# A change to a kernel

A Trainium2 kernel in Tile for eight cores. Each change is traced through the code before it is run; then its result is given, and at the end why.

## The inputs

From the reference program:

~~~python
kernel_name = 'mk_macaron_d2_jaxref_r8_83d8ac'
~~~

The reference program's inputs, by name, type and shape, before any split over the cores:

~~~text
L0_attn_x: bfloat16 [16, 512, 128]
L0_attn_Wq: bfloat16 [128, 128]
L0_attn_bq: bfloat16 [128]
L0_attn_Wk: bfloat16 [128, 128]
L0_attn_bk: bfloat16 [128]
L0_attn_Wv: bfloat16 [128, 128]
L0_attn_bv: bfloat16 [128]
L0_attn_Wo: bfloat16 [128, 128]
L0_attn_bo: bfloat16 [128]
L0_ffn_router_w: bfloat16 [128, 8]
L0_ffn_w1: bfloat16 [8, 128, 256]
L0_ffn_w3: bfloat16 [8, 128, 256]
L0_ffn_w2: bfloat16 [8, 256, 128]
L1_attn_ln_w: bfloat16 [128]
L1_attn_ln_b: bfloat16 [128]
L1_attn_W_qkv: bfloat16 [128, 384]
L1_attn_b_qkv: bfloat16 [384]
L1_attn_W_proj: bfloat16 [128, 128]
L1_attn_b_proj: bfloat16 [128]
L1_ffn_Wg: bfloat16 [128, 8]
L1_ffn_bg: bfloat16 [8]
L1_ffn_W1: bfloat16 [8, 128, 512]
L1_ffn_b1: bfloat16 [8, 512]
L1_ffn_W2: bfloat16 [8, 512, 128]
L1_ffn_b2: bfloat16 [8, 128]
~~~

## The kernel

This version passes the check below. Parts that the changes do not touch are left out, as marked.

~~~python
import concourse.bass as bass
import concourse.tile as tile
from concourse import mybir
BF = mybir.dt.bfloat16
HF = mybir.dt.float16
F32 = mybir.dt.float32
AF = mybir.ActivationFunctionType
OP = mybir.AluOpType
AX = mybir.AxisListType
P = 128
NB = 2
NT = 4
T = 512
E = 8
EPS = 1e-5
SCALE = 1.0 / (8.0 ** 0.5)
SHIFT1 = 30.0
SAFE = (1e18, 1e33)
LAGS = (0.5, 0.0, 0.3, 0.3)
URGENT = 40.0
def input_shard_spec():
    return {"L0_attn_x": (("core_a", "core_b", "hbm"), None, None)}
LAT = {"PE": 0.20, "ACT": 0.13, "DVE": 0.13, "POOL": 0.13, "SP": 2.0}
PSUM_BASE = {"mm": 0, "y": 4, "misc": 6}
class Buf:
    def __init__(self, tag=None, ap=None, shape=None, dt=None):
        self.tag, self.ap, self.shape, self.dt = tag, ap, shape, dt
        self.writers, self.readers, self.users = [], [], 0
        self.slot = None
    def __getitem__(self, k):
        return self.ap[k]
class Op:
    __slots__ = ("eng", "dur", "fn", "deps", "succ", "bufs", "prio", "left", "bias", "ready", "end", "idx", "lag", "tile")
class Graph:
    def __init__(self):
        self.ops = []
        self.bias = 0.0
    def op(self, eng, dur, fn, r=(), w=(), rw=(), after=(), lag=0.0, tile=None):
        o = Op()
        o.tile = tile
        o.lag = lag
        o.eng, o.dur, o.fn, o.bias, o.idx = eng, dur, fn, self.bias, len(self.ops)
        o.succ, o.ready, o.end = [], 0.0, None
        deps = set(after)
        for b in r:
            deps.update(b.writers)
            b.readers.append(o)
        for b in rw:
            deps.update(b.writers)
            deps.update(b.readers)
            b.writers, b.readers = [o], []
        for b in w:
            b.writers.append(o)
        o.bufs = list(dict.fromkeys(list(r) + list(w) + list(rw)))
        for b in o.bufs:
            b.users += 1
        o.deps = deps
        for d in deps:
            d.succ.append(o)
        o.left = len(deps)
        self.ops.append(o)
        return o
    def schedule(self, slots, alloc):
        for o in reversed(self.ops):
            o.prio = o.dur + max((s.prio - s.bias + (LAT.get(o.eng, 0.0) if s.eng != o.eng else 0.0) for s in o.succ), default=0.0)
            o.prio += o.bias
        free = {}
        state = {t: [0.0] * n for t, n in slots.items()}
        cand = [o for o in self.ops if o.left == 0]
        order, tiling = [], None
        def pick(b, taken=()):
            st = [None if (b.tag, i) in taken else t for i, t in enumerate(state[b.tag])]
            if b.shape == "pair":
                fit = [(max(st[i], st[i + 1]), i) for i in (0, 2) if st[i] is not None and st[i + 1] is not None]
            else:
                fit = [(t, i) for i, t in enumerate(st) if t is not None]
            return min(fit) if fit else None
        while cand:
            best = {}
            for o in cand:
                t = max(free.get(o.eng, 0.0), o.ready)
                ok, taken = True, set()
                for b in o.bufs:
                    if b.tag is not None and b.slot is None:
                        p = pick(b, taken)
                        if p is None:
                            ok = False
                            break
                        taken.add((b.tag, p[1]))
                        t = max(t, p[0])
                if not ok:
                    continue
                k = best.get(o.eng)
                if k is None or (t + 0.03 < k[0]) or (t <= k[0] + 0.03 and o.prio > k[1].prio):
                    best[o.eng] = (t, o)
            assert best, [(o.eng, o.prio, [b.tag for b in o.bufs]) for o in cand]
            t, o = min(best.values(), key=lambda x: (x[0], -x[1].prio))
            cand.remove(o)
            for b in o.bufs:
                if b.tag is not None and b.slot is None:
                    b.slot = pick(b)[1]
                    state[b.tag][b.slot] = None
                    if b.shape == "pair":
                        state[b.tag][b.slot + 1] = None
            o.end = t + o.dur
            if o.eng == "PE" and o.tile != tiling:
                o.end += 0.12
                tiling = o.tile
            free[o.eng] = o.end
            order.append((t, len(order), o))
            for b in o.bufs:
                b.users -= 1
                if b.users == 0 and b.tag is not None:
                    e = o.end + LAT.get(o.eng, 0.0)
                    state[b.tag][b.slot] = e
                    if b.shape == "pair":
                        state[b.tag][b.slot + 1] = e
            for s in o.succ:
                s.left -= 1
                s.ready = max(s.ready, o.end + s.lag + (LAT.get(o.eng, 0.0) if s.eng != o.eng or o.eng == "DVE" else 0.0))
                if s.left == 0:
                    cand.append(s)
        assert len(order) == len(self.ops), "operations left over"
        for t, _, o in sorted(order, key=lambda x: x[:2]):
            for b in o.bufs:
                if b.ap is None:
                    alloc(b)
            if o.fn is not None:
                o.fn()
        return max(o.end for o in self.ops)
def kernel(tc, ins, outs):
    nc = tc.nc
    V, S, G, PE, SY = nc.vector, nc.scalar, nc.gpsimd, nc.tensor, nc.sync
    ET = mybir.EngineType
    from contextlib import ExitStack
    ctx = ExitStack()
    with ctx:
        cp = ctx.enter_context(tc.sbuf_pool(name="consts", bufs=1))
        ps = ctx.enter_context(tc.psum_pool(name="ps", bufs=1))
        gr = Graph()
        slots = {"mm": 4, "y": 2, "misc": 2}
        sb = {}
        def tag(name, n, shape, dt):
            sb[name] = [cp.tile(shape, dt, name="%s_%d" % (name, i)) for i in range(n)]
            slots[name] = n
        for name, n, shape, dt in (
            ("st", 3, [P, NT, 6], F32), ("mv", 4, [P, NT, 2], F32), ("ve", 3, [P, NT], F32), ("rstd", 4, [P, NT], F32),
            ("nb", 3, [P, NT], F32), ("xn", 2, [P, NT, P], HF), ("xT", 4, [P, T], HF),
            ("l", 3, [P, NT, E], F32), ("m8", 3, [P, NT, E], F32), ("d", 3, [P, NT, E], F32), ("th", 3, [P, NT, E], F32),
            ("msk", 3, [P, NT, E], F32), ("den", 3, [P, NT, E], F32), ("ex", 3, [P, NT, E], F32),
            ("em", 3, [P, NT, E], F32), ("s2", 3, [P, NT], F32), ("s8", 3, [P, NT], F32), ("r2", 3, [P, NT], F32), ("wd", 3, [P, NT], F32),
            ("comb", 4, [P, NT, E], F32), ("cb", 3, [P, NT, E], HF), ("cT", 3, [P, T], HF),
            ("cbc", 8, [P, T], HF), ("xw", 10, [P, T], HF), ("sg", 10, [P, T], HF), ("h", 5, [P, T], HF),
            ("h1", 5, [P, 2, T], HF), ("QT", 2, [P, 8, T], HF), ("KT", 2, [P, T], HF), ("qa", 2, [P, T], HF),
            ("p0", 5, [P, 4, 2, 160], BF), ("p1", 5, [P, 4, T], BF), ("r", 2, [P, T], F32), ("o", 2, [P, T], F32),
            ("oT", 2, [P, T], HF), ("z", 3, [P, P], F32), ("zc", 2, [P, T], F32), ("junk", 1, [P, T], F32), ("tot", 2, [P, 2], F32), ("Vz", 2, [P, NT * 4, 160], HF),
        ):
            tag(name, n, shape, dt)
        uid = [0]
        def alloc(b):
            if b.tag in PSUM_BASE:
                shape = [P, 2, T] if b.shape == "pair" else b.shape
                key = "%s%d_%s_%s" % (b.tag, b.slot, "x".join(map(str, shape)), "h" if b.dt == HF else "b" if b.dt == BF else "f")
                b.ap = ps.tile(shape, b.dt or F32, name=key, tag=key, offset=2048 * (PSUM_BASE[b.tag] + b.slot))
            elif b.tag is not None:
                b.ap = sb[b.tag][b.slot]
        def sbuf(t):
            return Buf(t)
        def psum(t, shape, dt=F32):
            return Buf(t, shape=shape, dt=dt)
        def const(name, shape, dt):
            return Buf(None, cp.tile(shape, dt, name=name))
        def op(eng, dur, fn, **kw):
            return gr.op(eng, dur, fn, **kw)
        xb = [const("xb%d" % b, [P, NT, P], BF) for b in range(NB)]
        rw = const("rw", [P, E], BF)
        w1 = [const("w1%d" % i, [P, n, 256], BF) for i, n in enumerate((2, 6))]
        w3 = [const("w3%d" % i, [P, n, 256], BF) for i, n in enumerate((2, 6))]
        w2 = [const("w2%d" % i, [P, n, 2, P], BF) for i, n in enumerate((2, 6))]
        wraw = const("wraw", [P, 4, P], BF)
        bcols = const("bcols", [P, 6], BF)
        wqkv1 = const("wqkv1", [P, 3 * P], BF)
        wproj1 = const("wproj1", [P, P], BF)
        bob = const("bob", [P, 2, P], BF)
        b2 = const("b2", [P, P], BF)
        wgx = const("wgx", [P, E], BF)
        wgb = const("wgb", [P, E], BF)
        big = cp.tile([P, E * (1024 + 16)], BF, name="big")
        W1x = Buf(None, big[:, 0:E * 512].rearrange("p (e f) -> p e f", e=E))
        W1b = Buf(None, big[:, E * 512:E * 1024].rearrange("p (e f) -> p e f", e=E))
        W2 = const("W2", [P, E, 4, P], BF)
        def arrives(t, *bufs):
            op("DMA%d" % uid[0], t, None, w=bufs)
            uid[0] += 1
        def ldx(b):
            SY.dma_start(out=xb[b][:], in_=ins["L0_attn_x"][b].rearrange("(p t) h -> p t h", t=NT))
        ldx(0)
        SY.dma_start(out=rw[:], in_=ins["L0_ffn_router_w"][:, :])
        for i, (a, z) in enumerate(((0, 2), (2, 8))):
            SY.dma_start(out=w1[i][:], in_=ins["L0_ffn_w1"][a:z].rearrange("e h f -> h e f"))
            SY.dma_start(out=w3[i][:], in_=ins["L0_ffn_w3"][a:z].rearrange("e h f -> h e f"))
            SY.dma_start(out=w2[i][:], in_=ins["L0_ffn_w2"][a:z].rearrange("e (f c) h -> f e c h", f=P))
            if i == 0:
                ldx(1)
        for i, n in enumerate(("Wq", "Wk", "Wv", "Wo")):
            SY.dma_start(out=wraw[:, i, :], in_=ins["L0_attn_" + n][:, :])
        colsrc = [ins["L0_attn_bq"], ins["L0_attn_bv"],
                  ins["L1_attn_b_qkv"][0:128], ins["L1_attn_b_qkv"][256:384],
                  ins["L1_attn_ln_w"], ins["L1_attn_ln_b"]]
        with nc.allow_non_contiguous_dma(reason="bias columns"):
            for i, s_ in enumerate(colsrc):
                SY.dma_start(out=bcols[:, i:i + 1], in_=s_.rearrange("(p o) -> p o", o=1))
        SY.dma_start(out=bob[:, 0, :], in_=ins["L0_attn_bo"][:].partition_broadcast(P))
        SY.dma_start(out=bob[:, 1, :], in_=ins["L1_attn_b_proj"][:].partition_broadcast(P))
        SY.dma_start(out=wqkv1[:], in_=ins["L1_attn_W_qkv"][:, :])
        SY.dma_start(out=wproj1[:], in_=ins["L1_attn_W_proj"][:, :])
        arrives(2.4, xb[0])
# ... lines 218 to 225 left out
        mhalf = cp.tile([P, 8], F32, name="mhalf")
        G.memset(mhalf[:], -0.5)
        ident = cp.tile([P, P], BF, name="ident")
# ... lines 229 to 231 left out
        identh = cp.tile([P, P], HF, name="identh")
# ... lines 233 to 244 left out
        warm = cp.tile([P, T], BF, name="warm")
        V.memset(warm[:], 0.0)
        wps = ps.tile([P, T], F32, name="wps", tag="wps", offset=2048 * (PSUM_BASE["misc"] + 1))
# ... lines 248 to 255 left out
        def fill(dur, fn, *bufs):
            op("POOL", dur, fn, w=bufs, after=rst)
        for t_ in sb["Vz"]:
            S.activation(t_[:].rearrange("p a b -> p (a b)"), warm[:, 0:1].to_broadcast([P, NT * 4 * 160]), AF.Copy)
        def make_sel():
            G.affine_select(out=sel[:], in_=sel[:], compare_op=OP.not_equal, fill=1.0, base=0,
                            pattern=[[-1, E], [0, P]], channel_multiplier=1)
        def make_ones():
            G.memset(onesz[:], 0.0)
            G.memset(onesz[:].rearrange("p (s w) -> p s w", w=40)[:, :, 0:8], 1.0)
        def make_mask():
            G.memset(mask[:], 1.0)
            G.affine_select(out=mask[:], in_=mask[:], compare_op=OP.is_ge, fill=0.0, base=0,
                            pattern=[[1, 160]], channel_multiplier=-1)
            G.affine_select(out=mask[:], in_=mask[:], compare_op=OP.is_ge, fill=0.0, base=31,
                            pattern=[[-1, 160]], channel_multiplier=1)
# ... lines 272 to 275 left out
        pay = [cp.tile([P, w], BF, name="pay%d" % i) for i, w in enumerate(width)]
# ... lines 277 to 279 left out
        okr = cp.tile([P, 1], HF, name="okr")
        okf = cp.tile([P, 1], F32, name="okf")
        flag = cp.tile([1, 1], mybir.dt.int32, name="flag")
        R = {n: sb[n][0] for n in ("st", "mv", "ve", "xn", "xT", "l", "m8", "d", "msk", "ex", "em", "s2", "s8", "cb", "comb",
# ... lines 284 to 287 left out
        def redo(b):
            x = xs[b]
            nA, nB = [0], [0]
            def bank(i, shape, dt=F32):
                key = "redo%d_%s_%s" % (i, "x".join(map(str, shape)), "h" if dt == HF else "f")
                return ps.tile(shape, dt, name=key, tag=key, offset=2048 * (PSUM_BASE["misc"] + i))
# ... lines 294 to 318 left out
            def gates(wr, eps):
# ... lines 320 to 327 left out
                V.tensor_tensor(R["msk"][:], l[:], m8[:, :, 1:2].to_broadcast([P, NT, E]), OP.is_ge)
                S.activation(ex[:], d[:], AF.Exp)
                V.tensor_tensor(em[:], ex[:], R["msk"][:], OP.mult)
                V.tensor_reduce(s2[:], em[:], AX.X, OP.add)
# ... lines 332 to 381 left out
            def attn(L, wq, wk_, wv, wo):
# ... lines 383 to 403 left out
                for hd in range(16):
                    r = slice(32 * (hd // 4), 32 * (hd // 4) + 32)
                    for qt in range(NT):
# ... lines 407 to 414 left out
                        V.tensor_reduce(mx[:], sc[:], AX.X, OP.max)
                        V.tensor_scalar(mx[:], mx[:], -SCALE, None, OP.mult)
                        S.activation(p[:], sc[:], AF.Exp, bias=mx[:], scale=SCALE, accum_out=R["ve"][:, 0:1])
                        V.reciprocal(R["ve"][:, 0:1], R["ve"][:, 0:1])
                        V.tensor_scalar(p[:], p[:], R["ve"][:, 0:1], None, OP.mult)
# ... lines 420 to 462 left out
        def mm1(out, lhsT, rhs, start=True, stop=True, **kw):
            PE.matmul(out, lhsT, rhs, start=start, stop=stop, **kw)
        rst = []
        def urgent(f):
            def g(*a, **k):
                gr.bias, old = URGENT, gr.bias
                r = f(*a, **k)
                gr.bias = old
                return r
            return g
# ... lines 473 to 475 left out
            def f():
                for t in range(NT):
                    V.bn_stats(st[:, t, :], x[:, t, :])
            op("DVE", 0.81, f, r=[x], w=[st])
            def f():
                for t in range(NT):
                    V.bn_aggr(mv[:, t, :], st[:, t, :])
                V.tensor_scalar(ve[:], mv[:, :, 1], EPS, None, OP.add)
# ... lines 484 to 504 left out
            def f():
                for t in range(NT):
                    PE.transpose(tp[:, t, :], xn[:, t, :], identh[:])
            op("PE", 0.30, f, r=[xn], w=[tp])
            def f():
                o, i = (xT[:].rearrange("h (p t) -> h t p", t=NT), tp[:]) if natural else \
                    (xT[:], tp[:].rearrange("p t q -> p (t q)"))
                if act:
                    S.activation(o, i, AF.Copy)
                else:
                    V.tensor_copy(o, i)
            op("ACT" if act else "DVE", 0.48 if act else 0.6 if natural else 0.33, f, r=[tp], w=[xT])
            return xT
        def transposed(cb, cT):
            ctp = psum("misc", [E, NT, P], HF)
            def f():
                for t in range(NT):
                    PE.transpose(ctp[:, t, :], cb[:, t, :], identh[:])
            op("PE", 0.30, f, r=[cb], w=[ctp])
            op("DVE", 0.33, lambda: V.tensor_copy(cT[0:E, :], ctp[:].rearrange("p t q -> p (t q)")), r=[ctp], w=[cT])
        @urgent
        def route2(xT, wr, exp):
            lp = psum("misc", [P, NT, E])
            m8, dm, th, k1, k2, wl, wd, cb, cT = (sbuf(n) for n in ("m8", "s2", "s8", "msk", "em", "r2", "wd", "cb", "cT"))
            def f():
                for t in range(NT):
                    mm1(lp[:, t, :], xT[:, t * P:(t + 1) * P], wr[:])
            op("PE", 0.1, f, r=[xT, wr], w=[lp])
            def f():
                for t in range(NT):
                    V.max(m8[:, t, :], lp[:, t, :])
                V.tensor_tensor(dm[:], m8[:, :, 1], m8[:, :, 0], OP.subtract)
            op("DVE", 0.5, f, r=[lp], w=[m8, dm])
            ae = op("ACT", 0.12, lambda: S.activation(th[:], dm[:], AF.Exp) if exp else
                    S.activation(th[:], dm[:], AF.Tanh, scale=0.5), r=[dm], w=[th])
            def f():
                V.tensor_tensor(k1[:], lp[:], m8[:, :, 0:1].to_broadcast([P, NT, E]), OP.is_ge)
                V.tensor_tensor(k2[:], lp[:], m8[:, :, 1:2].to_broadcast([P, NT, E]), OP.is_ge)
            op("DVE", 0.2, f, r=[lp, m8], w=[k1, k2])
            def f():
                if exp:
                    V.tensor_scalar(wl[:], th[:], 1.0, None, OP.add)
                    V.reciprocal(wd[:], wl[:])
                    V.tensor_scalar(wl[:], wd[:], -0.5, 0.5, OP.mult, OP.add)
                    V.tensor_scalar(wd[:], wd[:], -0.5, None, OP.add)
                else:
                    V.tensor_scalar(wl[:], th[:], 0.25, 0.25, OP.mult, OP.add)
                    V.tensor_scalar(wd[:], th[:], -0.5, None, OP.mult)
            op("DVE", 0.6 if exp else 0.15, f, r=[th], w=[wl, wd])
            def f():
                V.tensor_tensor(k2[:], k2[:], wl[:].unsqueeze(2).to_broadcast([P, NT, E]), OP.mult)
                V.tensor_tensor(k1[:], k1[:], wd[:].unsqueeze(2).to_broadcast([P, NT, E]), OP.mult)
                V.tensor_tensor(cb[:], k1[:], k2[:], OP.add)
# ... lines 558 to 561 left out
        def route(xT, wr, eps):
# ... lines 563 to 565 left out
            def f():
                for t in range(NT):
                    mm1(lp[:, t, :], xT[:, t * P:(t + 1) * P], wr[:])
            op("PE", 0.1, f, r=[xT, wr], w=[lp])
            def f():
                V.tensor_copy(l[:], lp[:])
                for t in range(NT):
                    V.max(m8[:, t, :], l[:, t, :])
            op("DVE", 0.55, f, r=[lp], w=[l, m8])
            def f():
                V.tensor_tensor(d[:], l[:], m8[:, :, 0:1].to_broadcast([P, NT, E]), OP.subtract)
                V.tensor_tensor(msk[:], l[:], m8[:, :, 1:2].to_broadcast([P, NT, E]), OP.is_ge)
            op("DVE", 0.2, f, r=[l, m8], w=[d, msk])
            op("ACT", 0.12, lambda: S.activation(th[:], d[:], AF.Tanh, scale=0.5), r=[d], w=[th])
            def f():
                V.tensor_scalar(den[:], th[:], -1.0, 1.0, OP.mult, OP.add)
                V.reciprocal(den[:], den[:])
            op("DVE", 0.5, f, r=[th], w=[den])
            def f():
                V.scalar_tensor_tensor(ex[:], th[:], 1.0, den[:], OP.add, OP.mult)
                V.tensor_tensor(em[:], ex[:], msk[:], OP.mult)
                V.tensor_reduce(s2[:], em[:], AX.X, OP.add)
                if eps:
                    V.tensor_reduce(s8[:], ex[:], AX.X, OP.add)
                    V.scalar_tensor_tensor(s2[:], s8[:], eps, s2[:], OP.mult, OP.add)
            op("DVE", 1.0 if eps else 0.6, f, r=[msk, th, den], w=[em, s2, ex] + ([s8] if eps else []))
            def f():
                V.reciprocal(r2[:], s2[:])
                V.scalar_tensor_tensor(comb[:], em[:], 0.5, r2[:].unsqueeze(2).to_broadcast([P, NT, E]),
                                       OP.mult, OP.mult)
                V.tensor_copy(cb[:], comb[:])
# ... lines 597 to 606 left out
                    op("DVE", 0.33, lambda: V.tensor_tensor(xw[:], cbc[:], xT[:], OP.mult), r=[cbc, xT], w=[xw])
                else:
                    op("POOL", 1.11, lambda: G.tensor_tensor(xw[:], cbc[:], xT[:], OP.mult), r=[cbc, xT], w=[xw])
                return xw
            bc = psum("misc", [P, T])
            op("PE", 0.27, lambda: mm1(bc[:], sel[:, e, :], cT[:]), r=[sel, cT], w=[bc], after=after)
            if e < 2:
                op("DVE", 0.6, lambda: V.tensor_tensor(xw[:], bc[:], xT[:], OP.mult), r=[bc, xT], w=[xw])
            else:
                cbc = sbuf("cbc")
                op("ACT", 0.48, lambda: S.activation(cbc[:], bc[:], AF.Copy), r=[bc], w=[cbc])
                op("POOL", 1.11, lambda: G.tensor_tensor(xw[:], cbc[:], xT[:], OP.mult), r=[cbc, xT], w=[xw])
            return xw
        def wsel(w, e):
            return (w[0], e) if e < 2 else (w[1], e - 2)
        drams = []
        def ffn0_head(x, act, exp):
            mv, rs = stats(x)
            xT = normT(x, mv, rs, act=act)
            cT, early = route2(xT, rw, exp)
            return xT, cT, early
        def ffn0(x, xout, act, tab):
            xT, cT, _ = ffn0_head(x, act, False)
            if not act:
                wb = psum("y", [P, T])
                for i in range(16):
                    op("PE", 0.22, lambda: mm1(wb[:], warm[:, 0:P], warm[:]), w=[wb], after=xT.writers)
            return ffn0_body(x, xout, tab, xT, cT, E, 2 if act else 9)
        def ffn0_body(x, xout, tab, xT, cT, near=2, ahead=2):
            cD = None
            if near < E:
                cD = Buf(None, nc.dram_tensor("gates%d" % len(drams), [E, T], HF))
                drams.append(cD)
                op("SP", 0.3, lambda: SY.dma_start(out=cD[:, :], in_=cT[0:E, :]), r=[cT], w=[cD])
            y = psum("y", [P, NT, P])
            n = [0]
            acts, gs, us, ds = [], [], [], []
            for e in range(E):
                xw = gate(xT, cT, cD, e, ds[2 * e - 12:2 * e - 11] if e >= 6 else [], near)
                (a1, e_), (a3, _), (a2, _) = wsel(w1, e), wsel(w3, e), wsel(w2, e)
                for fc in range(2):
                    g, u, sg, h = psum("mm", [P, T]), psum("mm", [P, T]), sbuf("sg"), sbuf("h")
                    gs.append(op("PE", 0.27, lambda a1=a1, e_=e_, fc=fc, g=g: mm1(
                        g[:], a1[:, e_].rearrange("h (f c) -> h c f", c=2)[:, fc, :], xT[:]), r=[a1, xT], w=[g],
                        after=gs[-1:] + us[-ahead:1 - ahead] + tab[1]))
                    acts.append(op("ACT", 0.48, lambda g=g, sg=sg: S.activation(sg[:], g[:], AF.Silu), r=[g], w=[sg],
                                   after=tab[0]))
                    us.append(op("PE", 0.27, lambda a3=a3, e_=e_, fc=fc, u=u, xw=xw: mm1(
                        u[:], a3[:, e_].rearrange("h (f c) -> h c f", c=2)[:, fc, :], xw[:]), r=[a3, xw], w=[u],
                        after=us[-1:]))
                    op("DVE", 0.6, lambda u=u, sg=sg, h=h: V.tensor_tensor(h[:], u[:], sg[:], OP.mult), r=[u, sg], w=[h])
                    def down(a2=a2, e_=e_, fc=fc, h=h):
                        for t in range(NT):
                            mm1(y[:, t, :], h[:, t * P:(t + 1) * P], a2[:, e_, fc, :],
                                start=n[0] == 0, stop=n[0] >= 4 * (2 * E - 1), skip_group_check=True)
                            n[0] += 1
                    ds.append(op("PE", 0.27, down, r=[h, a2], w=[y], after=ds[-1:], lag=LAGS[2]))
            op("DVE", 0.6, lambda: V.tensor_tensor(xout[:], y[:], x[:], OP.add), r=[y] + ([x] if x is not xout else []),
               rw=[xout])
            return acts
        def ffn1(x, tab, outs_=None, first=(), parts=((0, NT),)):
            mv, rs = stats(x)
            xT = normT(x, mv, rs, const1=True)
            comb, cT = route(xT, wgh, 1e-8)
            yb = psum("misc", [P, NT, P])
            def f():
                for t in range(NT):
                    mm1(yb[:, t, :], cT[:, t * P:(t + 1) * P], b2[:])
            op("PE", 0.27, f, r=[cT, b2], w=[yb])
            op("DVE", 0.6, lambda: V.tensor_tensor(x[:], yb[:], x[:], OP.add), r=[yb], rw=[x])
            acts, gs, ds = [], list(first), []
            for part, p0, tiles, e in ((i, p0, n_, e) for i, (p0, n_) in enumerate(parts) for e in range(E)):
                y = psum("y", [P, NT, P])
                n = [0]
                units = max(tiles // 2, 1)
                nc_ = 4 // units
                cols = slice(p0 * P, (p0 + tiles) * P)
                one = tiles == 1
                for fh in range(units):
                    g, h = psum("mm", [P, T] if one else "pair"), sbuf("h1")
                    def f(e=e, fh=fh, g=g, nc_=nc_, cols=cols, one=one):
                        gv = g[:].rearrange("p (k n) -> p k n", k=4) if one else \
                            g[:].rearrange("p b (k n) -> p (b k) n", k=nc_ // 2)
                        for c in range(nc_):
                            mm1(gv[:, c, :], W1[e][:].rearrange("h (f c) -> h c f", c=4)[:, fh * nc_ + c, :],
                                xT[:, cols])
                    gs.append(op("PE", 0.27 if one else 0.53, f, r=[W1[e], xT], w=[g], after=gs[-1:] + tab[1]))
                    acts.append(op("ACT", 0.48 if one else 0.9, lambda g=g, h=h, one=one: S.activation(
                        h[:, 0, :] if one else h[:], g[:], AF.Gelu_apprx_tanh), r=[g], w=[h], after=tab[0]))
                    def down(e=e, fh=fh, h=h, y=y, n=n, nc_=nc_, units=units, tiles=tiles, one=one):
                        hv = h[:, 0, :].rearrange("p (k n) -> p k n", k=4) if one else \
                            h[:].rearrange("p b (k n) -> p (b k) n", k=nc_ // 2)
                        for t in range(tiles):
                            for c in range(nc_):
                                mm1(y[:, t, :], hv[:, c, t * P:(t + 1) * P], W2[:, e, fh * nc_ + c, :],
                                    start=n[0] == 0, stop=fh == units - 1 and c == nc_ - 1, skip_group_check=True)
                                n[0] += 1
                    ds.append(op("PE", 0.27 if one else 0.54, down, r=[h, W2], w=[y], after=ds[-1:], lag=LAGS[3]))
                last = outs_ is not None and e == E - 1
                dst = x
                if last:
                    dst = outs_[part]
                def f(e=e, y=y, p0=p0, dst=dst, tiles=tiles):
                    for t in range(tiles):
                        V.scalar_tensor_tensor(dst[:, t, :] if dst is not x else x[:, p0 + t, :], y[:, t, :],
                                               comb[:, p0 + t, e:e + 1], x[:, p0 + t, :], OP.mult, OP.add)
                op("DVE", 0.26 * tiles, f, r=[y, comb] + ([x] if last else []), rw=[dst])
            return acts, gs
        @urgent
        def qkv(zT, wq, wk_, wv, L, act):
            QT, KT, qa, Vz = sbuf("QT"), sbuf("KT"), sbuf("qa"), sbuf("Vz")
            qp, kp, vp = psum("misc", [P, T]), psum("misc", [P, T]), psum("misc", [P, NT, P])
            op("PE", 0.27, lambda: mm1(qp[:], wq[:], zT[:]), r=[wq, zT], w=[qp])
            op("DVE", 0.66, lambda: V.tensor_scalar(qa[:], qp[:], bt[:, 2 * L:2 * L + 1], None, OP.add), r=[qp, bt], w=[qa])
            op("PE", 0.27, lambda: mm1(kp[:], wk_[:], zT[:]), r=[wk_, zT], w=[kp])
            def copy(o, i):
                if act:
                    S.activation(o, i, AF.Copy)
                else:
                    V.tensor_copy(o, i)
            ce, cd = ("ACT", 0.48) if act else ("DVE", 0.6)
            op(ce, cd, lambda: copy(KT[:], kp[:]), r=[kp], w=[KT])
            for s in range(8 if L else 4):
                m = s if L else 8 + s
                op("DVE", 0.26, lambda s=s, m=m: V.tensor_scalar(QT[:, s, :], qa[:], ms[:, m:m + 1], None, OP.mult),
                   r=[qa, ms], w=[QT])
            def f():
                for t in range(NT):
                    mm1(vp[:, t, :], zT[:, t * P:(t + 1) * P], wv[:])
            op("PE", 0.27, f, r=[zT, wv], w=[vp])
            op(ce, cd, lambda: copy(Vz[:].rearrange("p t (s w) -> p (t s) w", w=40)[:, :, 0:8],
                                    vp[:].rearrange("p t (h d) -> p (t h) d", d=8)), r=[vp] + Vzero, w=[Vz])
            return QT, KT, Vz
        def av(acc, lhs, s, kt, rhs, cols, first, last):
            for j in range(4):
                mm1(acc[32 * j:32 * j + 32, cols], lhs(kt * 4 + j, s), rhs(j), start=first, stop=last,
                    skip_group_check=True)
        def ones_l(kj, s):
            return onesz[:, 32 * s:32 * s + 32]
        @urgent
        def proj(O, Z, wo, x, natural, act, chk):
            r, oT, junk, tot, (b, L) = sbuf("r"), sbuf("oT"), sbuf("junk"), sbuf("tot"), chk
            if L == 0:
                lz = sbuf("zc")
                la = op("ACT", 0.48, lambda: S.activation(lz[:], Z[:], AF.Ln), r=[Z], w=[lz])
                lb = op("ACT", 0.55, lambda: S.activation(r[:], lz[:], AF.Exp, scale=-1.0, accum_out=tot[:, 0:1]),
                        r=[lz], w=[r, tot])
                lc = op("ACT", 0.6, lambda: S.activation(junk[:], Z[:], AF.Copy, accum_out=tot[:, 1:2]), r=[Z], w=[junk, tot])
                oe = op("DVE", 0.6, lambda: V.tensor_tensor(oT[:], O[:], r[:], OP.mult), r=[O, r], w=[oT])
                op("DVE", 0.1, lambda: V.tensor_scalar(okb[b][:, L:L + 1], tot[:, 0:1], tot[:, 1:2], SAFE[L], OP.add, OP.is_lt),
                   r=[tot], w=[okb[b]])
                project(oT, wo, x, natural)
                return [oe, lc], [la, lb, lc]
            o, zc = sbuf("o"), sbuf("zc")
            oe = op("ACT" if act else "DVE", 0.48 if act else 0.6, lambda: S.activation(o[:], O[:], AF.Copy) if act else
                    V.tensor_copy(o[:], O[:]), r=[O], w=[o])
            ze = op("DVE", 0.6, lambda: V.tensor_copy(zc[:], Z[:]), r=[Z], w=[zc])
            for i in range(4):
                c = slice(i * P, i * P + P)
                op("DVE", 0.87, lambda c=c: V.reciprocal(r[:, c], zc[:, c]), r=[zc], w=[r])
                op("DVE", 0.2, lambda c=c: V.tensor_tensor(oT[:, c], o[:, c], r[:, c], OP.mult), r=[o, r], w=[oT])
            op("DVE", 0.63, lambda: V.scalar_tensor_tensor(junk[:], zc[:], 1.0, r[:], OP.mult, OP.add, accum_out=tot[:, 0:1]),
               r=[zc, r], w=[junk, tot])
            op("DVE", 0.1, lambda: V.tensor_scalar(okb[b][:, L:L + 1], tot[:, 0:1], SAFE[L], None, OP.is_lt), r=[tot], w=[okb[b]])
            project(oT, wo, x, natural)
            return [oe, ze], []
        @urgent
        def project(oT, wo, x, natural):
            y = psum("misc", [P, NT, P])
            def f():
                for t in range(NT):
                    l = oT[:].rearrange("c (p t) -> c t p", t=NT)[:, t, :] if natural else oT[:, t * P:(t + 1) * P]
                    mm1(y[:, t, :], l, wo[:])
            op("PE", 0.27, f, r=[oT, wo], w=[y])
            op("DVE", 0.6, lambda: V.tensor_tensor(x[:], y[:], x[:], OP.add), r=[y], rw=[x])
        def attn0(x, act, tab, prev, b):
            mv, rs = stats(x)
            zT = normT(x, mv, rs, natural=True, act=act)
            QT, KT, Vz = qkv(zT, wq0, wk0, wv0, 0, act)
            op("POOL", 1.22, lambda: G.tensor_tensor(x[:], x[:], bout[:, 0:1, :].to_broadcast([P, NT, P]), OP.add),
               r=[bout], rw=[x])
            O, Z = psum("y", [P, T]), psum("y", [P, T])
            acts, ss, avs, n = [], [], [], [0]
            for s in range(4):
                for kp in range(2):
                    Pb = sbuf("p0")
                    ws = (160, 160 if kp == 0 else 128)
                    w_ = sum(ws)
                    masked = []
                    for jj in range(2):
                        g = psum("mm", "pair")
                        def f(s=s, kp=kp, jj=jj, g=g, ws=ws):
                            for kk in range(2):
                                kt = kp * 2 + kk
                                for c in range(2):
                                    r = slice(64 * c + 32 * jj, 64 * c + 32 * jj + 32)
                                    mm1(g[:, c, kk * 160:kk * 160 + ws[kk]], KT[r, kt * P:(kt + 1) * P],
                                        QT[r, s, kt * P:kt * P + ws[kk]])
                        ss.append(op("PE", 0.17, f, r=[KT, QT], w=[g], after=ss[-1:] + tab[1], tile=32))
                        ex = op("ACT", 0.57 if kp == 0 else 0.53, lambda jj=jj, g=g, Pb=Pb, w_=w_: S.activation(
                            Pb[:, jj::2].rearrange("p j k q -> p j (k q)")[:, :, 0:w_], g[:, :, 0:w_], AF.Exp, scale=SCALE),
                            r=[g], w=[Pb], after=tab[0])
                        acts.append(ex)
                        def f(eng, kp=kp, jj=jj, Pb=Pb, ws=ws, s=s):
                            if kp == 0:
                                d = Pb[:, jj::2]
                                eng.tensor_tensor(d, d, mask[:].unsqueeze(1).unsqueeze(1).to_broadcast([P, 2, 2, 160]),
                                                OP.mult)
                            else:
                                for kk in range(2):
                                    d = Pb[:, jj::2, kk, 0:ws[kk]]
                                    eng.tensor_tensor(d, d, mask[:, 0:ws[kk]].unsqueeze(1).to_broadcast([P, 2, ws[kk]]),
                                                    OP.mult)
                        if False:
                            masked.append(op("POOL", 1.4, lambda f=f: f(G), r=[mask], after=[ex]))
                        else:
                            masked.append(op("DVE", 0.41, lambda f=f: f(V), r=[mask], after=[ex]))
                        masked[-1].bufs.append(Pb)
                        Pb.users += 1
                    def f(s=s, kp=kp, Pb=Pb, ws=ws):
                        a = n[0] == 0
                        n[0] += 1
                        for acc, lhs in ((O, lambda kj, s: Vz[:, kj, 32 * s:32 * s + 32]), (Z, ones_l)):
                            for kk in range(2):
                                kt = kp * 2 + kk
                                av(acc, lhs, s, kt, lambda j: Pb[:, j, kk, 0:ws[kk]],
                                   slice(kt * P, kt * P + ws[kk]), a and kk == 0, n[0] == 8 and kk == 1)
                    avs.append(op("PE", 0.5 if kp == 0 else 0.46, f, r=[Pb, Vz, onesz], w=[O, Z], after=masked + prev + avs[-1:],
                                  lag=LAGS[0], tile=128))
            prev, la = proj(O, Z, wo0, x, True, act, (b, 0))
            return acts + la, prev
        def attn1(x, tab, prev, b):
            mv, rs = stats(x)
            vz, rs2, r12 = sbuf("ve"), sbuf("rstd"), sbuf("rstd")
            def f():
                V.tensor_tensor(vz[:], rs[:], rs[:], OP.mult)
                V.tensor_tensor(vz[:], vz[:], mv[:, :, 1], OP.mult)
                V.tensor_scalar(vz[:], vz[:], EPS, None, OP.add)
            op("DVE", 0.6, f, r=[mv, rs], w=[vz])
            op("POOL", 0.98, lambda: G.tensor_tensor(rs2[:], vz[:], mhalf[:, 0:NT], OP.pow), r=[vz], w=[rs2])
            op("DVE", 0.07, lambda: V.tensor_tensor(r12[:], rs2[:], rs[:], OP.mult), r=[rs2, rs], w=[r12])
            zT = normT(x, mv, r12)
            QT, KT, Vz = qkv(zT, wq1, wk1, wv1, 1, False)
            for t in range(NT):
                z = sbuf("z")
                op("DVE", 0.25, lambda t=t, z=z: V.tensor_scalar(z[:], x[:, t, :], mv[:, t, 0:1], rs[:, t:t + 1],
                                                                 OP.subtract, OP.mult), r=[x, mv, rs], w=[z])
                def f(t=t, z=z):
                    G.tensor_tensor(z[:], z[:], bout[:, 1, :], OP.add)
                    G.tensor_tensor(x[:, t, :], x[:, t, :], z[:], OP.add)
                op("POOL", 0.8, f, r=[bout, z], rw=[x])
            O, Z = psum("y", [P, T]), psum("y", [P, T])
            acts, ss, avs, n = [], [], [], [0]
            for s in range(4):
                for kt in range(NT):
                    Pb = sbuf("p1")
                    for jj in range(2):
                        g = psum("mm", "pair")
                        def f(s=s, kt=kt, jj=jj, g=g):
                            for c in range(2):
                                r = slice(64 * c, 64 * c + 64)
                                mm1(g[:, c, :], KT[r, kt * P:(kt + 1) * P], QT[r, 4 * jj + s, :])
                        ss.append(op("PE", 0.27, f, r=[KT, QT], w=[g], after=ss[-1:] + tab[1], tile=64))
                        acts.append(op("ACT", 0.9, lambda jj=jj, g=g, Pb=Pb: S.activation(
                            Pb[:, jj::2, :], g[:], AF.Exp, bias=-SHIFT1, scale=SCALE), r=[g], w=[Pb], after=tab[0]))
                    def f(s=s, kt=kt, Pb=Pb):
                        a = n[0] == 0
                        n[0] += 1
                        for acc, lhs in ((O, lambda kj, s: Vz[:, kj, 32 * s:32 * s + 32]), (Z, ones_l)):
                            av(acc, lhs, s, kt, lambda j: Pb[:, j, :], slice(0, T), a, n[0] == 16)
                    avs.append(op("PE", 0.53, f, r=[Pb, Vz, onesz], w=[O, Z], after=prev + avs[-1:], lag=LAGS[1], tile=128))
            prev, _ = proj(O, Z, wproj1, x, False, False, (b, 1))
            return acts, prev
        def prep():
            def f():
                V.tensor_reduce(ms[:, 0:8], ident[:].rearrange("p (j s d) -> p s j d", s=8, d=8), AX.XY, OP.add)
                V.tensor_tensor(ms[:, 8:12], ms[:, 0:4], ms[:, 4:8], OP.add)
            op("DVE", 0.4, f, w=[ms])
            tpw = psum("misc", [P, 4, P], BF)
            def f():
                for i in range(4):
                    PE.transpose(tpw[:, i, :], wraw[:, i, :], ident[:])
            op("PE", 0.3, f, r=[wraw], w=[tpw])
            for i, dst in ((0, wq0), (1, wk0), (2, wv0), (3, wo0)):
                op("ACT", 0.16, lambda i=i, dst=dst: S.activation(dst[:], tpw[:, i, :], AF.Copy), r=[tpw], w=[dst])
            op("DVE", 0.07, lambda: V.tensor_copy(bc32[:], bcols[:]), r=[bcols], w=[bc32])
            lb = psum("misc", [P, 2])
            def f():
                for i in range(2):
                    mm1(lb[:, i:i + 1], wqkv1[:, 2 * i * P:(2 * i + 1) * P], bcols[:, 5:6])
            op("PE", 0.1, f, r=[wqkv1, bcols], w=[lb])
            def f():
                V.tensor_tensor(bt[:, 2:4], lb[:], bc32[:, 2:4], OP.add)
                V.tensor_copy(bt[:, 0:2], bc32[:, 0:2])
                V.tensor_copy(btb[:], bt[:])
            op("DVE", 0.4, f, r=[lb, bc32], w=[bt, btb])
            for i, dst in ((0, wq1), (1, wk1), (2, wv1)):
                op("DVE", 0.16, lambda i=i, dst=dst: V.tensor_scalar(dst[:], wqkv1[:, i * P:(i + 1) * P], bc32[:, 4:5],
                                                                     None, OP.mult), r=[wqkv1, bc32], w=[dst])
            po = psum("misc", [P, 2, P])
            def f():
                mm1(po[:, 0, :], btb[:, 1:2].to_broadcast([P, P]), wo0[:])
                mm1(po[:, 1, :], btb[:, 3:4].to_broadcast([P, P]), wproj1[:])
            op("PE", 0.15, f, r=[btb, wo0, wproj1], w=[po])
            op("DVE", 0.34, lambda: V.tensor_tensor(bout[:], po[:], bob[:], OP.add), r=[po, bob], w=[bout])
        def prep_late(after):
            op("POOL", 0.1, lambda: G.tensor_tensor(wgh[:], wgx[:], wgb[:], OP.subtract), r=[wgx, wgb], w=[wgh])
            for e in range(E):
                op("POOL", 1.11, lambda e=e: G.tensor_tensor(W1[e][:], W1x[:, e], W1b[:, e], OP.subtract),
                   r=[W1x, W1b], w=[W1[e]], after=after)
        xs = [const("xs%d" % b, [P, NT, P], F32) for b in range(NB)]
        every, at = [], 0
        for w in width:
            every.append(big[:, at:at + 8 * w].rearrange("p (r f) -> p r f", r=8))
            at += 8 * w
        out = outs[0]
        def send(i, queue):
            b, a, n = pieces[i]
            with tc.collective(replica_groups=[list(range(8))], shared_outs=[every[i]], sems=1) as cc:
                (recv,) = cc.sems
                cc.remote_dma_broadcast_einops(every[i], pay[i][:], remote_sem=recv, repeat="R p f -> S p R f")
                cc.wait_inc(recv, 16, acquire=[every[i]])
            for r in range(0, 8, 2):
                queue.dma_start(out=out[:].rearrange("(r b) (p t) h -> b p r t h", b=NB, t=NT)[b, :, r:r + 2, a:a + n],
                                in_=every[i][:, r:r + 2, 0:n * P].rearrange("p r (t h) -> p r t h", t=n))
        def table(acts, fn=None):
            over = op("NONE", 0.0, None, after=acts)
            return [op("ACT", 1.28, fn, after=[over])], [over]
        tab, prev, gs = ([], []), [], []
        for k in range(6):
            if k == 2:
                continue
            acts, p2 = [], prev
            for b in range(NB):
                x = xs[b]
                if k == 0:
                    acts += ffn0(xb[b], x, b == 1, tab)
                    if b == 1:
                        gates_done = [o for o in gr.ops if o.eng == "POOL"][-1:]
                        fill(0.3, make_ones, onesz)
                        fill(0.8, make_mask, mask)
                        prep()
                        prep_late(gates_done)
                elif k == 1:
                    a, p2 = attn0(x, True, tab, p2, b)
                    acts += a
                elif k == 3:
                    acts += ffn1(x, tab)[0]
                elif k == 4:
                    a, p2 = attn1(x, tab, p2, b)
                    acts += a
                else:
                    mine = [i for i, p_ in enumerate(pieces) if p_[0] == b]
                    gs = ffn1(x, tab, [ob[i] for i in mine], gs[-1:], [pieces[i][1:] for i in mine])[1]
                    for i in mine:
                        snd = op("POOL", 1.0, lambda i=i: send(i, SY), r=[ob[i]] + (okb if i == 0 else []))
                        op("OUT%d" % i, 9.0 * sum(p_[2] for p_ in pieces[i + 1:]) / 2 + 1, None, after=[snd])
            prev = p2
            if k == 0:
                tab = table(acts, lambda: S.preload_act_table_set("natural_log_exp_and_others"))
            elif k == 1:
                heads = [ffn0_head(xs[b], True, b == 0) for b in range(NB)]
                tab = table(acts + heads[0][-1])
                acts = []
                for b in range(NB):
                    acts += ffn0_body(xs[b], xs[b], tab, *heads[b][:-1])
                tab = table(acts)
            elif k < 5:
                tab = table(acts)
        with tc.manual_schedule(engines={ET.PE, ET.Activation, ET.DVE, ET.Pool, ET.SP}):
            gr.schedule(slots, alloc)
            V.tensor_reduce(okf[:], every[0][:, :, 512:516], AX.XY, OP.add)
            V.tensor_copy(okr[:], okf[:])
            cnt = ps.tile([1, 1], F32, name="cnt", tag="cnt", offset=2048 * PSUM_BASE["misc"])
            mm1(cnt[:], okr[:], ones1[:])
            V.tensor_scalar(flag[:], cnt[:], 32.0 * P - 0.5, None, OP.is_lt)
            v = nc.values_load(flag[:], min_val=0, max_val=1)
            with tc.If(v != 0, preferred_fallthrough_block=False):
                for b in range(NB):
                    redo(b)
                for i in range(len(pieces)):
                    send(i, S)
~~~

## The check

Each version is built for the chip and then run in the instruction-level simulator with its race detector on. The run must end, and the outputs must be finite and agree with the reference within bounds. A version can fail by a data race, a semaphore race, a deadlock, NaN or inf, wrong values, a read of memory that it has not written, or a refusal by the build. The simulator fills memory that was never written with NaN and refuses most reads of bytes that still belong to an earlier tile. Tile gives a tile its slot at its first write; tiles of one tag take their slots in the order in which the code first writes them, while other ready work may be reordered; a deadlock over slots is found when the kernel is built.

## Change 1, to the kernel above

~~~diff
--- before.py
+++ after.py
@@ -804,7 +804,7 @@
                                         QT[r, s, kt * P:kt * P + ws[kk]])
                         ss.append(op("PE", 0.17, f, r=[KT, QT], w=[g], after=ss[-1:] + tab[1], tile=32))
                         ex = op("ACT", 0.57 if kp == 0 else 0.53, lambda jj=jj, g=g, Pb=Pb, w_=w_: S.activation(
-                            Pb[:, jj::2].rearrange("p j k q -> p j (k q)")[:, :, 0:w_], g[:, :, 0:w_], AF.Exp, scale=SCALE),
+                            Pb[:, jj::2].rearrange("p j k q -> p j (k q)")[:, :, 0:w_], g[:, :, 0:w_], AF.Exp, bias=120.0, scale=SCALE),
                             r=[g], w=[Pb], after=tab[0])
                         acts.append(ex)
                         def f(eng, kp=kp, jj=jj, Pb=Pb, ws=ws, s=s):
~~~

### Trace

1. The diff has one hunk. In `attn0`, the Exp that reads score pair `g` (tag "mm", banks 0-3 in pairs) and writes `Pb[:, jj::2]` (tag "p0", BF) gains `bias=120.0`. Shapes, slots, dependencies, semaphores and PSUM banks stay as they were.

2. Is the operand legal? The Trainium skill's ScalarE page gives `func(scale * in + bias)` with an immediate or a `[128,1]` bias. `attn1` already passes a Python float, `bias=-SHIFT1` = -30.0. No printed line shows how a float bias is turned into an operand, so a build objection to 120.0 cannot be read from the code. It stays a small open chance.

3. Is any order disturbed? The op is still `r=[g], w=[Pb], after=tab[0]`, with the same durations in the graph. The list schedule therefore comes out in the same order with the same slots. For s=0, kp=0, jj=0, g takes a pair, Pb takes a p0 slot and the mask op follows `after=[ex]`. A middle trip (s=2, kp=0) and the last (s=3, kp=1, jj=1, w_=288) have the same shape as before. No new race, deadlock or allocation arises.

4. What values does the Exp now produce? The argument is 0.35355*g + 120. The fp32 limit is about 88.7, since exp(88.7) is near 3.4e38, and bf16 has the same range. Staying finite needs 0.35355*g < -31.3, so g < about -88.5. Here g is a dot product over head width 8 of projected, normalised activations. At g=0 the exact result is exp(120) = 1.3e52, which is beyond fp32. The skill also says exp's input of +Inf gives +Inf. For ordinary scores, nearly all of Pb is therefore inf from the first trip s=0, kp=0, jj=0.

5. Would a shift cancel in the softmax? A common factor exp(120) cancels between O and Z only while both are finite. With exp(-30) in `attn1` it does. Here it is lost at the write of Pb, before any division.

6. What comes next? The mask op computes `d * mask` on the vector engine. `mask` is 1.0 inside the 32-wide band and 0.0 outside it (two affine_selects with `fill=0.0`). Outside the band, inf * 0 = NaN. The matmuls in `av` then multiply Pb by `onesz`, which holds zeros in columns 8..39 of each 40, and by Vz, which has zero padding and both signs. O and Z accumulate NaN. In `proj`, L=0, Ln(NaN) and Exp give NaN in `r`, `oT` is NaN, and `project` adds it into `x`.

7. Does the safety path rescue the outputs? `okb` is `(tot0 + tot1) is_lt 1e18`. If a NaN compares false, it holds 0. The count then falls under `32.0 * P - 0.5` = 4095.5, flag becomes 1, and `tc.If(v != 0)` runs `redo(b)` and sends all pieces again. Its softmax uses `mx` times `-SCALE` as bias, so it is not shifted by 120 and could give finite, right values. Its `attn` and `norm` are partly left out and cannot be checked in full. The final DRAM contents may therefore be right.

8. Does that close the suspicion? Only for the final output. The redo starts after the whole fast graph has executed. By then, inf has stood in Pb and NaN in the masked Pb, O, Z, x, the statistics of every later layer, the routing and the payload sent by `send`. The first `out` writes carry NaN as well, until the second sends overwrite them. No printed line clamps or screens Pb between the Exp and the mask op. The check lists NaN or inf on the way, and the simulator treats NaN as the sign of unwritten memory, so a stop at an intermediate value comes before the branch.

9. Weighing: order, space and slots are unchanged. The overflow is certain for ordinary scores and is met in the first attention trip. The competing forecast is a pass through `redo`, if non-finite intermediates are tolerated and only the final output is judged. A refusal over the float bias is less likely. The forecast is non-finite values, first as inf in Pb at the Exp with bias 120 and then as NaN at the mask multiply.

Verdict before the run: it produces NaN or inf (chance of passing: 32 in 100).

### Result

The version produced NaN or inf.

~~~text
concourse.bass_interp.WorkerFailure: Worker process crashed during simulation: 1 (exit code 1), 2 (exit code 1), 3 (exit code 1), 4 (exit code 1), 5 (exit code 1), 6 (exit code 1), 7 (exit code 1), 8 (exit code 1)
Worker 1 raised bass_rust.NonfiniteError: dt.float32@mm0_128x2x512_f_903_set:[[1024, 128], [512, 2], [1, 320]]_acted has 81920 nonfinite elements, 100%
(The other workers' errors are in this exception's `raised`, and on stderr.)
~~~

## Trying a fix

Step 4 found it: `bias=120.0` puts the Exp beyond fp32. The message's `mm0`, 128 partitions by 2 by 320 (`w_` at `kp == 0`), makes 81920 elements, 100% of them nonfinite. A smaller positive bias keeps the shift, which cancels between `O` and `Z`.

~~~diff
--- before.py
+++ after.py
@@ -805,5 +805,5 @@
                         ss.append(op("PE", 0.17, f, r=[KT, QT], w=[g], after=ss[-1:] + tab[1], tile=32))
                         ex = op("ACT", 0.57 if kp == 0 else 0.53, lambda jj=jj, g=g, Pb=Pb, w_=w_: S.activation(
-                            Pb[:, jj::2].rearrange("p j k q -> p j (k q)")[:, :, 0:w_], g[:, :, 0:w_], AF.Exp, bias=120.0, scale=SCALE),
+                            Pb[:, jj::2].rearrange("p j k q -> p j (k q)")[:, :, 0:w_], g[:, :, 0:w_], AF.Exp, bias=8.0, scale=SCALE),
                             r=[g], w=[Pb], after=tab[0])
                         acts.append(ex)
~~~

A bias of 8.0 multiplies every exponential by about 2981, so ordinary scores stay finite, the mask gives true zeros, and the factor cancels in `oT`. The build took 120.0, so a float should be accepted again. The risk is that `Z` was already large: its sum could pass `SAFE[0]` of 1e18 and send the run into `redo`. With a factor near 3e3 against that limit, this is unlikely, and a pass is expected. Chance of passing: 92 in 100.

The patched version passed the check.

The run confirms that the build takes 8.0 and that the outputs agree with the reference; whether `redo` ran is not shown, and the patched version was not run on a chip. The patch cures the fault with no added order. It gives up the size of the shift, 8.0 in place of 120.0, but keeps its place and its sign.

## Why change 1 failed

The deciding rule comes from the message: an activation result that is non-finite stops the run at that instruction. The fp32 arithmetic rests on `func(scale * in + bias)` from the Trainium skill's ScalarE page. Before the change the Exp in `attn0` had no bias, so ordinary scores stayed far below the limit.

The printed code has a fallback, `redo(b)`, with its own `mx` shift. Parts of it are left out, and the failing run stopped before it. On a chip the infinities would arise too. This recomputation is meant to replace the outputs there, but nothing shown here tells whether it would.

The trace in hindsight. The cause was found. Step 4 decided it: its threshold of about -88.5 and its 1.3e52 both recount correctly, and its "nearly all" turned out to be every element of the first reported operand. Step 8 rightly held that `redo` cannot help, because the stop comes earlier. The result settles that doubt, and also step 2's doubt about the float bias, since the program was built and ran.

Step 8's reason, NaN as a sign of unwritten memory, was a guess: the message shows a check on the activation's own fp32 result, which was already non-finite before the mask multiply of step 6 was reached. Step 7 rested partly on left-out lines of `redo` and on NaN comparing false, which the failing run did not reach. The patched version's pass fits step 5: a shift that stays finite cancels between `O` and `Z`.

To carry over. When a constant is added inside a softmax Exp, add it to the scaled scores and compare with about 88.7 before relying on cancellation. A later recomputation does not help where the simulator rejects the first non-finite activation result.
